# Conditional attention residual kernel: start-up products moved to split float32r operands, PE warm-up matmuls, and the Vector engine's per-chunk work re-cut into smaller pieces

A Trainium2 kernel in raw Bass, reviewed for correctness before it was run.

## The reference

~~~python
import numpy as np
import jax
import jax.numpy as jnp
def _softmax(x, axis=-1):
    return jax.nn.softmax(x, axis=axis)
def _gelu(x):
    return jax.nn.gelu(x, approximate=True)
def _silu(x):
    return jax.nn.silu(x)
def _sigmoid(x):
    return jax.nn.sigmoid(x)
def _layernorm(x, axis=-1, eps=1e-05):
    m = jnp.mean(x, axis=axis, keepdims=True)
    v = jnp.var(x, axis=axis, keepdims=True)
    return (x - m) / jnp.sqrt(v + eps)
def _scatter_add(tgt, idx, src, axis=0):
    return tgt.at[idx].add(src)
def _segment_sum(src, seg, n):
    return jax.ops.segment_sum(src, seg, n)
kernel_name = 'mk_cond_resid_d1_seqx_r2_7f8ea8'
def setup_inputs(seed: int=0):
    np.random.seed(seed)
    _w = jnp.asarray
    def _rec_inputs():
        import jax
        import jax.numpy as jnp
        _rk = jax.random.key(seed)
        x = -5.722e-05 + 0.9998 * jax.random.normal(jax.random.fold_in(_rk, 1), (2, 2048, 512), jnp.float32)
        _lenS = 2048 - jax.random.randint(jax.random.fold_in(_rk, 7), (2,), 0, max(1, 2048 // 4) + 1, jnp.int32)
        _lenS2 = 2048 - jax.random.randint(jax.random.fold_in(_rk, 8), (2,), 0, max(1, 2048 // 4) + 1, jnp.int32)
        cond_1024 = -0.0142567 + 1.00875 * jax.random.normal(jax.random.fold_in(_rk, 11), (2, 512), jnp.float32)
        return (x, cond_1024)
    x, cond_1024 = _rec_inputs()
    def _L0_cond_setup():
        import jax, jax.numpy as jnp
        import numpy as np
        MODEL_DIM = 512
        NUM_HEADS = 16
        HEAD_DIM = MODEL_DIM // NUM_HEADS
        BATCH = 16
        KEY_LEN = 2048
        key = jax.random.key(seed)
        ks = jax.random.split(key, 10)
        u = lambda k, shape: jax.random.uniform(k, shape, jnp.float32, -0.5, 0.5)
        return {'hidden_states': jax.random.normal(ks[0], (BATCH, 1, MODEL_DIM), jnp.float32), 'key_value_states': jax.random.normal(ks[1], (BATCH, KEY_LEN, MODEL_DIM), jnp.float32), 'Wq': u(ks[2], (MODEL_DIM, MODEL_DIM)), 'bq': u(ks[3], (MODEL_DIM,)), 'Wk': u(ks[4], (MODEL_DIM, MODEL_DIM)), 'bk': u(ks[5], (MODEL_DIM,)), 'Wv': u(ks[6], (MODEL_DIM, MODEL_DIM)), 'bv': u(ks[7], (MODEL_DIM,)), 'Wo': u(ks[8], (MODEL_DIM, MODEL_DIM)), 'bo': u(ks[9], (MODEL_DIM,))}
    _L0_cond_all = _L0_cond_setup()
    _L0_cond_in = {k: v for k, v in _L0_cond_all.items() if k in ('Wq', 'bq', 'Wk', 'bk', 'Wv', 'bv', 'Wo', 'bo')}
    del _L0_cond_all
    return {'x': x, 'cond_1024': cond_1024, 'L0_cond_Wq': _L0_cond_in['Wq'], 'L0_cond_bq': _L0_cond_in['bq'], 'L0_cond_Wk': _L0_cond_in['Wk'], 'L0_cond_bk': _L0_cond_in['bk'], 'L0_cond_Wv': _L0_cond_in['Wv'], 'L0_cond_bv': _L0_cond_in['bv'], 'L0_cond_Wo': _L0_cond_in['Wo'], 'L0_cond_bo': _L0_cond_in['bo']}
def reference(x, cond_1024, L0_cond_Wq, L0_cond_bq, L0_cond_Wk, L0_cond_bk, L0_cond_Wv, L0_cond_bv, L0_cond_Wo, L0_cond_bo):
    import jax
    import jax.numpy as jnp
    def _L0_cond_ref(hidden_states, key_value_states, Wq, bq, Wk, bk, Wv, bv, Wo, bo):
        import jax, jax.numpy as jnp
        import numpy as np
        MODEL_DIM = 512
        NUM_HEADS = 16
        HEAD_DIM = MODEL_DIM // NUM_HEADS
        BATCH = 16
        KEY_LEN = 2048
        B, K = (key_value_states.shape[0], key_value_states.shape[1])
        H, Dh = (NUM_HEADS, HEAD_DIM)
        q = hidden_states @ Wq.T + bq
        k = key_value_states @ Wk.T + bk
        v = key_value_states @ Wv.T + bv
        q = q.reshape(B, 1, H, Dh).transpose(0, 2, 1, 3)
        k = k.reshape(B, K, H, Dh).transpose(0, 2, 1, 3)
        v = v.reshape(B, K, H, Dh).transpose(0, 2, 1, 3)
        q = q / jnp.sqrt(jnp.asarray(Dh, q.dtype))
        scores = jnp.einsum('bhqd,bhkd->bhqk', q, k)[:, :, 0, :]
        attn = jnp.clip(scores, 0.0, 1.0)
        context = attn[..., None] * v
        context = context.transpose(0, 2, 1, 3).reshape(B, K, H * Dh)
        output = context @ Wo.T + bo
        return output
    x = x + _L0_cond_ref(cond_1024[:, None, :], x, L0_cond_Wq, L0_cond_bq, L0_cond_Wk, L0_cond_bk, L0_cond_Wv, L0_cond_bv, L0_cond_Wo, L0_cond_bo)
    return x
_drawn_inputs = setup_inputs
def setup_inputs(seed=0):
    import zlib
    import numpy as np
    out = dict(_drawn_inputs(seed))
    spreads = {}
    factors = {'L0_cond_bo': 5.945}
    for name, (base, spread) in spreads.items():
        noise = np.random.default_rng([zlib.crc32(name.encode()), seed]).standard_normal(out[name].shape)
        drawn = base * np.exp(spread * noise) if base else spread * noise
        out[name] = jnp.asarray(drawn.astype(out[name].dtype))
    for name, factor in factors.items():
        out[name] = (out[name] * factor).astype(out[name].dtype)
    return out
~~~

## The kernel before

This version passed the check below.

~~~python
from contextlib import ExitStack
import numpy as np
import concourse.bass as bass
from concourse import mybir
P = 128
BATCH = 2
LEN = 2048
D = 512
HEADS = 16
HEAD_DIM = D // HEADS
KT = D // P
MT = D // P
NT = D // P
ROWS = 512
PER_BATCH = LEN // ROWS
CHUNKS = BATCH * PER_BATCH
REP = P // HEADS
CHUNK = KT * ROWS
SCALE = float(HEAD_DIM) ** -0.5
ROW_HI, ROW_LO, ROW_SMALL = 0, HEADS, 2 * HEADS
C_SELECT = 0
C_SAME = C_SELECT + P
C_HEAD = C_SAME + P
C_LO = C_HEAD + HEADS
C_ALL = C_LO + 1
F32 = mybir.dt.float32
F32R = mybir.dt.float32r
ALU = mybir.AluOpType
ACT = mybir.ActivationFunctionType
def build(nc, x_t, wv_t, wo_t, wq_t, wk_t, cond_t, columns, constants, out_t):
    with ExitStack() as ctx:
        def sb(name, shape, dtype=F32):
            return ctx.enter_context(nc.sbuf_tensor(name, shape, dtype))
        def sem(name):
            return ctx.enter_context(nc.semaphore(name))
        x_all = sb("x_all", [P, CHUNKS * CHUNK])
        def staged(chunk):
            return x_all[:, chunk * CHUNK:(chunk + 1) * CHUNK].rearrange("p (t n) -> p t n", t=KT)
        wv_raw, wo_raw, wk_raw, wq_raw = (staged(c) for c in (4, 5, 6, 7))
        x_hi = sb("x_hi", [P, BATCH, KT, ROWS], F32R)
        x_lo = sb("x_lo", [P, BATCH, KT, ROWS], F32R)
        wv_hi = sb("wv_hi", [P, KT, D], F32R)
        wv_lo = sb("wv_lo", [P, KT, D], F32R)
        wo_hi = sb("wo_hi", [P, MT, D], F32R)
        wo_lo = sb("wo_lo", [P, MT, D], F32R)
        a_for_hi = sb("a_for_hi", [P, BATCH, KT, P], F32R)
        a_for_lo = sb("a_for_lo", [P, BATCH, KT, P], F32R)
        select = sb("select", [P, P], F32R)
        score_hi = sb("score_hi", [P, ROWS], F32R)
        score_parts = sb("score_parts", [P, ROWS], F32R)
        relu = sb("relu", [P, ROWS])
        attn = sb("attn", [P, ROWS])
        context = sb("context", [P, MT, ROWS])
        ctx_hi = sb("ctx_hi", [P, BATCH, MT, ROWS], F32R)
        ctx_lo = sb("ctx_lo", [P, BATCH, MT, ROWS], F32R)
        cond = sb("cond", [P, KT, BATCH])
        cols = sb("cols", [P, 4, MT])
        const = sb("const", [P, C_ALL])
        q_sum = sb("q_sum", [P, MT, BATCH])
        q_heads = sb("q_heads", [P, MT, BATCH, HEADS])
        bk_q = sb("bk_q", [P, MT, BATCH])
        c_score = sb("c_score", [P, BATCH])
        bq, bk, bv, bo = (cols[:, n, :] for n in range(4))
        def bank(name):
            return ctx.enter_context(nc.psum_tensor(name, [P, 512], F32))
        v_bank = [bank(f"v_bank{m}") for m in range(MT)]
        o_bank = [bank(f"o_bank{n}") for n in range(2)]
        s_bank = bank("s_bank")
        b_bank = bank("b_bank")
        q_psum = o_bank[0][:, 0:MT * BATCH].rearrange("p (m b) -> p m b", m=MT)
        c_psum = o_bank[0][:, 64:64 + BATCH]
        a_psum = o_bank[1][:, 0:KT * BATCH * HEADS].rearrange("p (k b h) -> p k b h", k=KT, b=BATCH)
        wv_loaded = [sem(f"wv_loaded{k}") for k in range(KT)]
        x0_loaded = [sem(f"x0_loaded{k}") for k in range(KT)]
        small_loaded = sem("small_loaded")
        wq_loaded = sem("wq_loaded")
        wk_loaded = sem("wk_loaded")
        wo_loaded = sem("wo_loaded")
        x_loaded = sem("x_loaded")
        stored = sem("stored")
        wv_hi_ready, wv_lo_ready = sem("wv_hi_ready"), sem("wv_lo_ready")
        wo_hi_ready, wo_lo_ready = sem("wo_hi_ready"), sem("wo_lo_ready")
        q_done, q_sum_ready, q_ready = sem("q_done"), sem("q_sum_ready"), sem("q_ready")
        a_done, c_done = sem("a_done"), sem("c_done")
        zeros_ready, a_hi_ready, a_ready = sem("zeros_ready"), sem("a_hi_ready"), sem("a_ready")
        c_ready, select_ready = sem("c_ready"), sem("select_ready")
        x0_hi_ready = sem("x0_hi_ready")
        x_hi_ready = sem("x_hi_ready")
        x_lo_ready = sem("x_lo_ready")
        score_done, score_hi_ready, score_parts_ready = sem("score_done"), sem("score_hi_ready"), sem("score_parts_ready")
        spread_done, relu_ready, attn_ready = sem("spread_done"), sem("relu_ready"), sem("attn_ready")
        v_done, context_ready = sem("v_done"), sem("context_ready")
        ctx_hi_ready, ctx_lo_ready = sem("ctx_hi_ready"), sem("ctx_lo_ready")
        o_done, out_ready = sem("o_done"), sem("out_ready")
        def wait(eng, semaphore, count):
            if not isinstance(count, int) or count > 0:
                eng.wait_ge(semaphore, count)
        def x_chunk(c, first=0, tiles=KT):
            return x_all[:, bass.ds(c * CHUNK + first * ROWS, tiles * ROWS)]
        block = ctx.enter_context(nc.Block())
        @block.sync
        def _(sp):
            def x0_and_wv(k):
                sp.dma_start(x_chunk(0, k, 1), x_t[0, :, k * ROWS:(k + 1) * ROWS]).then_inc(x0_loaded[k], 16)
                sp.dma_start(wv_raw[:, k, :], wv_t[:, k, :]).then_inc(wv_loaded[k], 16)
            x0_and_wv(0)
            for to, of in ((cond[:, :, :], cond_t), (cols[:, :, :], columns), (const[:, :], constants)):
                sp.dma_start(to, of).then_inc(small_loaded, 16)
            sp.dma_start(wq_raw, wq_t).then_inc(wq_loaded, 16)
            x0_and_wv(1)
            sp.dma_start(wk_raw, wk_t).then_inc(wk_loaded, 16)
            x0_and_wv(2)
            x0_and_wv(3)
            sp.dma_start(x_chunk(1), x_t[1]).then_inc(x_loaded, 16)
            sp.dma_start(wo_raw, wo_t).then_inc(wo_loaded, 16)
            sp.wait_ge(wv_lo_ready, KT)
            sp.wait_ge(wo_lo_ready, MT)
            sp.wait_ge(a_done, 1)
            with sp.Fori(2, CHUNKS) as c:
                sp.wait_ge(x_loaded, 16 * c - 16)
                sp.dma_start(x_chunk(c), x_t[bass.ds(c, 1)].rearrange("a p n -> (a p) n")).then_inc(x_loaded, 16)
            with sp.Fori(0, CHUNKS - 1) as c:
                sp.wait_ge(out_ready, NT * c + NT)
                sp.dma_start(out_t[bass.ds(c, 1)].rearrange("a p n -> (a p) n"), x_chunk(c)).then_inc(stored, 16)
            for n in range(NT):
                sp.wait_ge(out_ready, NT * (CHUNKS - 1) + n + 1)
                sp.dma_start(out_t[CHUNKS - 1, :, n * ROWS:(n + 1) * ROWS], x_chunk(CHUNKS - 1, n, 1)).then_inc(stored, 16)
            sp.wait_ge(stored, 16 * (CHUNKS - 1 + NT))
        @block.tensor
        def _(pe):
            def product(out, w_hi, w_lo, y_hi, y_lo, first, last):
                pe.matmul(out, w_hi, y_hi, start=first, stop=False)
                pe.matmul(out, w_hi, y_lo, start=False, stop=False)
                return pe.matmul(out, w_lo, y_hi, start=False, stop=last)
            def value_tile(b, m, k):
                at = slice(m * P, (m + 1) * P)
                return product(v_bank[m][:, :], wv_hi[:, k, at], wv_lo[:, k, at],
                               x_hi[:, b, k, :], x_lo[:, b, k, :], k == 0, k == KT - 1)
            def scores(c, b):
                wait(pe, x_lo_ready, KT * c + KT)
                wait(pe, score_parts_ready, c)
                for k in range(KT):
                    pe.matmul(s_bank[:, :], a_for_hi[:, b, k, :], x_hi[:, b, k, :], start=k == 0, stop=False)
                    mm = pe.matmul(s_bank[:, :], a_for_lo[:, b, k, :], x_lo[:, b, k, :], start=False, stop=k == KT - 1)
                mm.then_inc(score_done, 1)
            def values(c, b, m):
                wait(pe, context_ready, MT * (c - 1) + m + 1)
                for k in range(KT):
                    mm = value_tile(b, m, k)
                mm.then_inc(v_done, 1)
            def spread(c):
                wait(pe, score_parts_ready, c + 1)
                wait(pe, relu_ready, c)
                pe.matmul(b_bank[:, :], select[:, :], score_parts[:, :], start=True, stop=True).then_inc(spread_done, 1)
            def outputs(c, b):
                if isinstance(c, int) and c == 0:
                    pe.wait_ge(wo_lo_ready, MT)
                wait(pe, ctx_lo_ready, MT * c + MT)
                for n in range(NT):
                    wait(pe, out_ready, NT * c + n - 1)
                    at = slice(n * P, (n + 1) * P)
                    for m in range(MT):
                        mm = product(o_bank[n % 2][:, :], wo_hi[:, m, at], wo_lo[:, m, at],
                                     ctx_hi[:, b, m, :], ctx_lo[:, b, m, :], m == 0, m == MT - 1)
                    mm.then_inc(o_done, 1)
            def step(c, b):
                scores(c, b)
                values(c, b, 0)
                spread(c)
                for m in range(1, MT):
                    values(c, b, m)
                outputs(c - 1, 1 - b)
            def first_values(k):
                pe.wait_ge(x0_hi_ready, k + 1)
                pe.wait_ge(wv_hi_ready, k + 1)
                at = [slice(m * P, (m + 1) * P) for m in range(MT)]
                for m in range(MT):
                    pe.matmul(v_bank[m][:, :], wv_hi[:, k, at[m]], x_hi[:, 0, k, :], start=k == 0, stop=False)
                pe.wait_ge(x_lo_ready, k + 1)
                for m in range(MT):
                    pe.matmul(v_bank[m][:, :], wv_hi[:, k, at[m]], x_lo[:, 0, k, :], start=False, stop=False)
                pe.wait_ge(wv_lo_ready, k + 1)
                for m in range(MT):
                    mm = pe.matmul(v_bank[m][:, :], wv_lo[:, k, at[m]], x_hi[:, 0, k, :], start=False, stop=k == KT - 1)
                    if k == KT - 1:
                        mm.then_inc(v_done, 1)
            first_values(0)
            pe.wait_ge(wq_loaded, 16)
            pe.wait_ge(small_loaded, 48)
            for m in range(MT):
                for t in range(KT):
                    mm = pe.matmul(q_psum[:, m, :], wq_raw[:, t, m * P:(m + 1) * P], cond[:, t, :],
                                   start=t == 0, stop=t == KT - 1)
            mm.then_inc(q_done, 1)
            first_values(1)
            pe.wait_ge(wk_loaded, 16)
            pe.wait_ge(q_ready, 2)
            for k in range(KT):
                for m in range(MT):
                    mm = pe.matmul(a_psum[:, k, :, :], wk_raw[:, m, k * P:(k + 1) * P], q_heads[:, m, :, :],
                                   start=m == 0, stop=m == MT - 1)
            mm.then_inc(a_done, 1)
            for m in range(MT):
                mm = pe.matmul(c_psum, const[:, C_SAME:C_SAME + P], bk_q[:, m, :], start=m == 0, stop=m == MT - 1)
            mm.then_inc(c_done, 1)
            first_values(2)
            pe.wait_ge(a_ready, 2 * BATCH)
            scores(0, 0)
            first_values(3)
            pe.wait_ge(select_ready, 1)
            spread(0)
            pe.wait_ge(c_ready, 1)
            step(1, 1)
            with pe.Fori(0, PER_BATCH - 1) as i:
                for b in range(BATCH):
                    step(2 * i + 2 + b, b)
            outputs(CHUNKS - 1, 1)
        @block.scalar
        def _(act):
            for k in range(KT):
                act.wait_ge(x0_loaded[k], 16)
                nc.scalar.copy(x_hi[:, 0, k, :], x_chunk(0, k, 1)).then_inc(x0_hi_ready, 1)
                act.wait_ge(wv_loaded[k], 16)
                nc.scalar.copy(wv_hi[:, k, :], wv_raw[:, k, :]).then_inc(wv_hi_ready, 1)
            def hi_of_x(c, b):
                act.wait_ge(x_loaded, 16 * c)
                wait(act, v_done, MT * (c - 1))
                nc.scalar.copy(x_hi[:, b, :, :].rearrange("p k n -> p (k n)"), x_chunk(c)).then_inc(x_hi_ready, 1)
            def step(c, b):
                wait(act, score_done, c + 1)
                wait(act, score_parts_ready, c)
                nc.scalar.copy(score_hi[:, :], s_bank[:, :]).then_inc(score_hi_ready, 1)
                wait(act, spread_done, c + 1)
                wait(act, attn_ready, c)
                nc.scalar.activation(relu[:, :], b_bank[:, :], ACT.Relu, bias=c_score[:, b:b + 1]).then_inc(relu_ready, 1)
                for m in range(MT):
                    wait(act, context_ready, MT * c + m + 1)
                    if m == 0:
                        wait(act, o_done, NT * (c - 1))
                    nc.scalar.copy(ctx_hi[:, b, m, :], context[:, m, :]).then_inc(ctx_hi_ready, 1)
            hi_of_x(1, 1)
            act.wait_ge(c_ready, 1)
            step(0, 0)
            act.wait_ge(wo_loaded, 16)
            for m in range(MT):
                nc.scalar.copy(wo_hi[:, m, :], wo_raw[:, m, :]).then_inc(wo_hi_ready, 1)
            step(1, 1)
            with act.Fori(0, PER_BATCH - 1) as i:
                for b in range(BATCH):
                    hi_of_x(2 * i + 2 + b, b)
                    step(2 * i + 2 + b, b)
        @block.gpsimd
        def _(pool):
            nc.gpsimd.memset(a_for_hi[:, :, :, :].bitcast(F32), 0.0).then_inc(zeros_ready, 1)
            nc.gpsimd.memset(a_for_lo[:, :, :, :].bitcast(F32), 0.0).then_inc(zeros_ready, 1)
            pool.wait_ge(small_loaded, 48)
            nc.gpsimd.tensor_copy(select[:, :], const[:, C_SELECT:C_SELECT + P]).then_inc(select_ready, 1)
        @block.vector
        def _(dve):
            def lo_part(to, of, hi):
                return nc.vector.tensor_tensor(to, of, hi.bitcast(F32), ALU.subtract)
            def first_lo(k):
                dve.wait_ge(x0_hi_ready, k + 1)
                lo_part(x_lo[:, 0, k, :], x_chunk(0, k, 1), x_hi[:, 0, k, :]).then_inc(x_lo_ready, 1)
                dve.wait_ge(wv_hi_ready, k + 1)
                lo_part(wv_lo[:, k, :], wv_raw[:, k, :], wv_hi[:, k, :]).then_inc(wv_lo_ready, 1)
            first_lo(0)
            dve.wait_ge(q_done, 1)
            dve.wait_ge(small_loaded, 48)
            nc.vector.tensor_tensor(q_sum[:, :, :], q_psum, bq.unsqueeze(2).to_broadcast([P, MT, BATCH]),
                                    ALU.add).then_inc(q_sum_ready, 1)
            dve.wait_ge(q_sum_ready, 1)
            nc.vector.scalar_tensor_tensor(
                out=q_heads[:, :, :, :].rearrange("p m b h -> p (m b) h"),
                in0=q_sum[:, :, :].rearrange("p m b -> p (m b)").unsqueeze(2).to_broadcast([P, MT * BATCH, HEADS]),
                scalar=SCALE, in1=const[:, C_HEAD:C_HEAD + HEADS].unsqueeze(1).to_broadcast([P, MT * BATCH, HEADS]),
                op0=ALU.mult, op1=ALU.mult).then_inc(q_ready, 1)
            nc.vector.scalar_tensor_tensor(
                out=bk_q[:, :, :], in0=q_sum[:, :, :], scalar=SCALE,
                in1=bk.unsqueeze(2).to_broadcast([P, MT, BATCH]), op0=ALU.mult, op1=ALU.mult).then_inc(q_ready, 1)
            first_lo(1)
            dve.wait_ge(a_done, 1)
            dve.wait_ge(zeros_ready, 2)
            for b in range(BATCH):
                a = a_psum[:, :, b, :]
                hi = a_for_hi[:, b, :, ROW_HI:ROW_HI + HEADS]
                nc.vector.tensor_copy(hi, a).then_inc(a_hi_ready, 1)
                nc.vector.tensor_copy(a_for_hi[:, b, :, ROW_LO:ROW_LO + HEADS], a)
                nc.vector.tensor_copy(a_for_lo[:, b, :, ROW_HI:ROW_HI + HEADS], a)
                nc.vector.tensor_copy(a_for_lo[:, b, :, ROW_LO:ROW_LO + HEADS], a).then_inc(a_ready, 1)
                dve.wait_ge(a_hi_ready, b + 1)
                lo_part(a_for_hi[:, b, :, ROW_SMALL:ROW_SMALL + HEADS], a, hi).then_inc(a_ready, 1)
            first_lo(2)
            first_lo(3)
            dve.wait_ge(c_done, 1)
            nc.vector.tensor_copy(c_score[:, :], c_psum).then_inc(c_ready, 1)
            def split_scores(c):
                wait(dve, score_hi_ready, c + 1)
                wait(dve, spread_done, c)
                nc.vector.scalar_tensor_tensor(
                    out=score_parts[:, :], in0=score_hi[:, :].bitcast(F32), scalar=const[:, C_LO:C_LO + 1],
                    in1=s_bank[:, :], op0=ALU.mult, op1=ALU.add).then_inc(score_parts_ready, 1)
            def lo_of_context(c, b, m):
                wait(dve, ctx_hi_ready, MT * c + m + 1)
                lo_part(ctx_lo[:, b, m, :], context[:, m, :], ctx_hi[:, b, m, :]).then_inc(ctx_lo_ready, 1)
            def contexts(c, b):
                wait(dve, relu_ready, c + 1)
                nc.vector.tensor_scalar(attn[:, :], relu[:, :], 1.0, None, ALU.min).then_inc(attn_ready, 1)
                wait(dve, attn_ready, c + 1)
                for m in range(MT):
                    wait(dve, v_done, MT * c + m + 1)
                    nc.vector.scalar_tensor_tensor(
                        out=context[:, m, :], in0=v_bank[m][:, :], scalar=bv[:, m:m + 1], in1=attn[:, :],
                        op0=ALU.add, op1=ALU.mult).then_inc(context_ready, 1)
                    if m >= 1:
                        lo_of_context(c, b, m - 1)
                lo_of_context(c, b, MT - 1)
            def add_outputs(c):
                for n in range(NT):
                    wait(dve, o_done, NT * c + n + 1)
                    x_tile = x_chunk(c, n, 1)
                    nc.vector.scalar_tensor_tensor(
                        out=x_tile, in0=o_bank[n % 2][:, :], scalar=bo[:, n:n + 1], in1=x_tile,
                        op0=ALU.add, op1=ALU.add).then_inc(out_ready, 1)
            def lo_of_x(c, b):
                wait(dve, x_hi_ready, c)
                lo_part(x_lo[:, b, :, :], x_chunk(c), x_hi[:, b, :, :]).then_inc(x_lo_ready, KT)
            split_scores(0)
            lo_of_x(1, 1)
            contexts(0, 0)
            split_scores(1)
            for m in range(MT):
                dve.wait_ge(wo_hi_ready, m + 1)
                lo_part(wo_lo[:, m, :], wo_raw[:, m, :], wo_hi[:, m, :]).then_inc(wo_lo_ready, 1)
            contexts(1, 1)
            with dve.Fori(0, PER_BATCH - 1) as i:
                for b in range(BATCH):
                    c = 2 * i + 2 + b
                    lo_of_x(c, b)
                    add_outputs(c - 2)
                    split_scores(c)
                    contexts(c, b)
            add_outputs(CHUNKS - 2)
            add_outputs(CHUNKS - 1)
def constant_columns():
    const = np.zeros((P, C_ALL), np.float32)
    p = np.arange(P)
    head = p // REP
    for first in (ROW_HI, ROW_LO, ROW_SMALL):
        const[first:first + HEADS, C_SELECT:C_SELECT + P] = np.arange(HEADS)[:, None] == head[None, :]
    const[:, C_SAME:C_SAME + P] = head[:, None] == head[None, :]
    const[:, C_HEAD:C_HEAD + HEADS] = head[:, None] == np.arange(HEADS)[None, :]
    const[ROW_LO:ROW_LO + HEADS, C_LO] = -1.0
    return const
def by_value_tile(w):
    w = w.reshape(HEADS, MT, REP, *w.shape[1:])
    return np.moveaxis(w, 1, 2).reshape(P, MT, *w.shape[3:])
def kernel(x, cond_1024, L0_cond_Wq, L0_cond_bq, L0_cond_Wk, L0_cond_bk, L0_cond_Wv, L0_cond_bv, L0_cond_Wo,
           L0_cond_bo):
    import concourse.bacc as bacc
    from concourse.bass_utils import run_bass_kernel_spmd
    x, cond, Wq, bq, Wk, bk, Wv, bv, Wo, bo = (
        np.asarray(a) for a in (x, cond_1024, L0_cond_Wq, L0_cond_bq, L0_cond_Wk, L0_cond_bk, L0_cond_Wv,
                                L0_cond_bv, L0_cond_Wo, L0_cond_bo))
    def in_by_out(w):
        w = by_value_tile(w).reshape(P, MT, KT, P)
        return w.transpose(3, 2, 1, 0).reshape(P, KT, D)
    laid = {
        "x_t": x.reshape(BATCH, PER_BATCH, ROWS, KT, P).transpose(1, 0, 4, 3, 2).reshape(CHUNKS, P, CHUNK),
        "wv_t": in_by_out(Wv),
        "wo_t": by_value_tile(Wo.T),
        "wq_t": in_by_out(Wq),
        "wk_t": by_value_tile(Wk),
        "cond_t": cond.reshape(BATCH, KT, P).transpose(2, 1, 0),
        "columns": np.stack([by_value_tile(bq), by_value_tile(bk), by_value_tile(bv), bo.reshape(NT, P).T], axis=1),
        "constants": constant_columns(),
    }
    laid = {name: np.ascontiguousarray(a) for name, a in laid.items()}
    nc = bacc.Bacc("TRN2", target_bir_lowering=False, num_devices=1)
    ins = [nc.dram_tensor(name, a.shape, mybir.dt.from_np(a.dtype), kind="ExternalInput").ap()
           for name, a in laid.items()]
    out = nc.dram_tensor("out_t", (CHUNKS, P, CHUNK), F32, kind="ExternalOutput").ap()
    build(nc, *ins, out)
    r = run_bass_kernel_spmd(nc, [laid], core_ids=[0])
    out = r.results[0]["out_t"].reshape(PER_BATCH, BATCH, P, NT, ROWS)
    return out.transpose(1, 0, 4, 3, 2).reshape(BATCH, LEN, D)
~~~

## The change

The change speeds up the start of the kernel and evens out the Vector engine's work. The query and key-projection products now run as float32r matmuls on hi and lo parts of `Wq`, `Wk`, `cond` and `q_heads`, and the weight parts borrow `ctx_hi` and `ctx_lo`, which are idle at that point. Zero-valued bf16 matmuls warm the PE clock while the first loads arrive. The Vector engine's `contexts`, `add_outputs` and `lo_of_x` are broken into per-tile steps and interleaved, so that scores, context tiles and output additions reach the other engines sooner.

~~~diff
--- before.py
+++ after.py
@@ -15,8 +15,9 @@
 PER_BATCH = LEN // ROWS
 CHUNKS = BATCH * PER_BATCH
 REP = P // HEADS
 CHUNK = KT * ROWS
+WARM_UP = 9
 SCALE = float(HEAD_DIM) ** -0.5
 ROW_HI, ROW_LO, ROW_SMALL = 0, HEADS, 2 * HEADS
 C_SELECT = 0
 C_SAME = C_SELECT + P
@@ -52,13 +53,19 @@
         attn = sb("attn", [P, ROWS])
         context = sb("context", [P, MT, ROWS])
         ctx_hi = sb("ctx_hi", [P, BATCH, MT, ROWS], F32R)
         ctx_lo = sb("ctx_lo", [P, BATCH, MT, ROWS], F32R)
+        wq_hi, wq_lo = ctx_hi[:, 0, :, :], ctx_lo[:, 0, :, :]
+        wk_hi, wk_lo = ctx_hi[:, 1, :, :], ctx_lo[:, 1, :, :]
         cond = sb("cond", [P, KT, BATCH])
+        cond_parts = sb("cond_parts", [P, KT, 2, BATCH], F32R)
+        warm = context[:, 0, :].bitcast(mybir.dt.bfloat16)
         cols = sb("cols", [P, 4, MT])
         const = sb("const", [P, C_ALL])
         q_sum = sb("q_sum", [P, MT, BATCH])
-        q_heads = sb("q_heads", [P, MT, BATCH, HEADS])
+        q_heads = sb("q_heads", [P, MT, BATCH * HEADS])
+        q_heads_parts = sb("q_heads_parts", [P, MT, 2, BATCH * HEADS], F32R)
+        a_sum = sb("a_sum", [P, KT, BATCH, HEADS])
         bk_q = sb("bk_q", [P, MT, BATCH])
         c_score = sb("c_score", [P, BATCH])
         bq, bk, bv, bo = (cols[:, n, :] for n in range(4))
         def bank(name):
@@ -66,22 +73,28 @@
         v_bank = [bank(f"v_bank{m}") for m in range(MT)]
         o_bank = [bank(f"o_bank{n}") for n in range(2)]
         s_bank = bank("s_bank")
         b_bank = bank("b_bank")
-        q_psum = o_bank[0][:, 0:MT * BATCH].rearrange("p (m b) -> p m b", m=MT)
-        c_psum = o_bank[0][:, 64:64 + BATCH]
-        a_psum = o_bank[1][:, 0:KT * BATCH * HEADS].rearrange("p (k b h) -> p k b h", k=KT, b=BATCH)
+        q_psum = o_bank[0][:, 0:MT * 2 * BATCH].rearrange("p (m s b) -> p m s b", m=MT, s=2)
+        c_psum = o_bank[0][:, 64:64 + MT * BATCH].rearrange("p (m b) -> p m b", m=MT)
+        a_psum = o_bank[1][:, 0:KT * 2 * BATCH * HEADS].rearrange("p (k s n) -> p k s n", k=KT, s=2)
         wv_loaded = [sem(f"wv_loaded{k}") for k in range(KT)]
         x0_loaded = [sem(f"x0_loaded{k}") for k in range(KT)]
         small_loaded = sem("small_loaded")
-        wq_loaded = sem("wq_loaded")
-        wk_loaded = sem("wk_loaded")
+        wq_loaded = [sem(f"wq_loaded{k}") for k in range(KT)]
+        wk_loaded = [sem(f"wk_loaded{m}") for m in range(MT)]
         wo_loaded = sem("wo_loaded")
         x_loaded = sem("x_loaded")
         stored = sem("stored")
         wv_hi_ready, wv_lo_ready = sem("wv_hi_ready"), sem("wv_lo_ready")
         wo_hi_ready, wo_lo_ready = sem("wo_hi_ready"), sem("wo_lo_ready")
-        q_done, q_sum_ready, q_ready = sem("q_done"), sem("q_sum_ready"), sem("q_ready")
+        warm_ready = sem("warm_ready")
+        wq_hi_ready, wq_lo_ready = sem("wq_hi_ready"), sem("wq_lo_ready")
+        wk_hi_ready, wk_lo_ready = sem("wk_hi_ready"), sem("wk_lo_ready")
+        cond_hi_ready, cond_ready = sem("cond_hi_ready"), sem("cond_ready")
+        q_done, q_half_ready, q_sum_ready, q_scaled = sem("q_done"), sem("q_half_ready"), sem("q_sum_ready"), sem("q_scaled")
+        q_hi_ready, q_ready = sem("q_hi_ready"), sem("q_ready")
+        a_half_ready, a_sum_ready = sem("a_half_ready"), sem("a_sum_ready")
         a_done, c_done = sem("a_done"), sem("c_done")
         zeros_ready, a_hi_ready, a_ready = sem("zeros_ready"), sem("a_hi_ready"), sem("a_ready")
         c_ready, select_ready = sem("c_ready"), sem("select_ready")
         x0_hi_ready = sem("x0_hi_ready")
@@ -103,20 +116,23 @@
             def x0_and_wv(k):
                 sp.dma_start(x_chunk(0, k, 1), x_t[0, :, k * ROWS:(k + 1) * ROWS]).then_inc(x0_loaded[k], 16)
                 sp.dma_start(wv_raw[:, k, :], wv_t[:, k, :]).then_inc(wv_loaded[k], 16)
             x0_and_wv(0)
+            x0_and_wv(1)
             for to, of in ((cond[:, :, :], cond_t), (cols[:, :, :], columns), (const[:, :], constants)):
                 sp.dma_start(to, of).then_inc(small_loaded, 16)
-            sp.dma_start(wq_raw, wq_t).then_inc(wq_loaded, 16)
-            x0_and_wv(1)
-            sp.dma_start(wk_raw, wk_t).then_inc(wk_loaded, 16)
+            for k in range(KT):
+                sp.dma_start(wq_raw[:, k, :], wq_t[:, k, :]).then_inc(wq_loaded[k], 16)
+            for m in range(MT):
+                sp.dma_start(wk_raw[:, m, :], wk_t[:, m, :]).then_inc(wk_loaded[m], 16)
             x0_and_wv(2)
             x0_and_wv(3)
             sp.dma_start(x_chunk(1), x_t[1]).then_inc(x_loaded, 16)
             sp.dma_start(wo_raw, wo_t).then_inc(wo_loaded, 16)
             sp.wait_ge(wv_lo_ready, KT)
             sp.wait_ge(wo_lo_ready, MT)
-            sp.wait_ge(a_done, 1)
+            sp.wait_ge(wk_lo_ready, MT)
+            sp.wait_ge(wq_lo_ready, KT)
             with sp.Fori(2, CHUNKS) as c:
                 sp.wait_ge(x_loaded, 16 * c - 16)
                 sp.dma_start(x_chunk(c), x_t[bass.ds(c, 1)].rearrange("a p n -> (a p) n")).then_inc(x_loaded, 16)
             with sp.Fori(0, CHUNKS - 1) as c:
@@ -183,29 +199,38 @@
                 for m in range(MT):
                     mm = pe.matmul(v_bank[m][:, :], wv_lo[:, k, at[m]], x_hi[:, 0, k, :], start=False, stop=k == KT - 1)
                     if k == KT - 1:
                         mm.then_inc(v_done, 1)
+            def small_product(out, w_hi, w_lo, y_parts, first, last):
+                pe.matmul(out, w_hi, y_parts, start=first, stop=False)
+                return pe.matmul(out[:, 0, :], w_lo, y_parts[:, 0, :], start=False, stop=last)
+            pe.wait_ge(warm_ready, 1)
+            for _ in range(WARM_UP):
+                pe.matmul(b_bank[:, :], warm[:, 0:P], warm[:, 0:ROWS], start=True, stop=True)
             first_values(0)
-            pe.wait_ge(wq_loaded, 16)
-            pe.wait_ge(small_loaded, 48)
-            for m in range(MT):
-                for t in range(KT):
-                    mm = pe.matmul(q_psum[:, m, :], wq_raw[:, t, m * P:(m + 1) * P], cond[:, t, :],
-                                   start=t == 0, stop=t == KT - 1)
+            first_values(1)
+            pe.wait_ge(cond_ready, 1)
+            pe.wait_ge(wq_hi_ready, KT)
+            pe.wait_ge(wq_lo_ready, KT)
+            for m in range(MT):
+                at = slice(m * P, (m + 1) * P)
+                for k in range(KT):
+                    mm = small_product(q_psum[:, m, :, :], wq_hi[:, k, at], wq_lo[:, k, at], cond_parts[:, k, :, :],
+                                       k == 0, k == KT - 1)
             mm.then_inc(q_done, 1)
-            first_values(1)
-            pe.wait_ge(wk_loaded, 16)
-            pe.wait_ge(q_ready, 2)
+            pe.wait_ge(q_ready, 1)
+            pe.wait_ge(wk_hi_ready, MT)
+            pe.wait_ge(wk_lo_ready, MT)
             for k in range(KT):
-                for m in range(MT):
-                    mm = pe.matmul(a_psum[:, k, :, :], wk_raw[:, m, k * P:(k + 1) * P], q_heads[:, m, :, :],
-                                   start=m == 0, stop=m == MT - 1)
+                at = slice(k * P, (k + 1) * P)
+                for m in range(MT):
+                    mm = small_product(a_psum[:, k, :, :], wk_hi[:, m, at], wk_lo[:, m, at], q_heads_parts[:, m, :, :],
+                                       m == 0, m == MT - 1)
             mm.then_inc(a_done, 1)
-            for m in range(MT):
-                mm = pe.matmul(c_psum, const[:, C_SAME:C_SAME + P], bk_q[:, m, :], start=m == 0, stop=m == MT - 1)
-            mm.then_inc(c_done, 1)
+            pe.matmul(c_psum, const[:, C_SAME:C_SAME + P], bk_q[:, :, :], start=True, stop=True).then_inc(c_done, 1)
             first_values(2)
-            pe.wait_ge(a_ready, 2 * BATCH)
+            pe.wait_ge(x_lo_ready, KT)
+            pe.wait_ge(a_ready, 3 * BATCH)
             scores(0, 0)
             first_values(3)
             pe.wait_ge(select_ready, 1)
             spread(0)
@@ -216,13 +241,23 @@
                     step(2 * i + 2 + b, b)
             outputs(CHUNKS - 1, 1)
         @block.scalar
         def _(act):
-            for k in range(KT):
+            def first_hi(k):
                 act.wait_ge(x0_loaded[k], 16)
                 nc.scalar.copy(x_hi[:, 0, k, :], x_chunk(0, k, 1)).then_inc(x0_hi_ready, 1)
                 act.wait_ge(wv_loaded[k], 16)
                 nc.scalar.copy(wv_hi[:, k, :], wv_raw[:, k, :]).then_inc(wv_hi_ready, 1)
+            first_hi(0)
+            first_hi(1)
+            for k in range(KT):
+                act.wait_ge(wq_loaded[k], 16)
+                nc.scalar.copy(wq_hi[:, k, :], wq_raw[:, k, :]).then_inc(wq_hi_ready, 1)
+            for m in range(MT):
+                act.wait_ge(wk_loaded[m], 16)
+                nc.scalar.copy(wk_hi[:, m, :], wk_raw[:, m, :]).then_inc(wk_hi_ready, 1)
+            first_hi(2)
+            first_hi(3)
             def hi_of_x(c, b):
                 act.wait_ge(x_loaded, 16 * c)
                 wait(act, v_done, MT * (c - 1))
                 nc.scalar.copy(x_hi[:, b, :, :].rearrange("p k n -> p (k n)"), x_chunk(c)).then_inc(x_hi_ready, 1)
@@ -263,38 +298,59 @@
                 dve.wait_ge(x0_hi_ready, k + 1)
                 lo_part(x_lo[:, 0, k, :], x_chunk(0, k, 1), x_hi[:, 0, k, :]).then_inc(x_lo_ready, 1)
                 dve.wait_ge(wv_hi_ready, k + 1)
                 lo_part(wv_lo[:, k, :], wv_raw[:, k, :], wv_hi[:, k, :]).then_inc(wv_lo_ready, 1)
+            nc.vector.memset(context[:, 0, :], 0.0).then_inc(warm_ready, 1)
             first_lo(0)
+            first_lo(1)
+            dve.wait_ge(small_loaded, 48)
+            nc.vector.tensor_copy(cond_parts[:, :, 0, :], cond[:, :, :]).then_inc(cond_hi_ready, 1)
+            dve.wait_ge(cond_hi_ready, 1)
+            lo_part(cond_parts[:, :, 1, :], cond[:, :, :], cond_parts[:, :, 0, :]).then_inc(cond_ready, 1)
+            for k in range(KT):
+                dve.wait_ge(wq_hi_ready, k + 1)
+                lo_part(wq_lo[:, k, :], wq_raw[:, k, :], wq_hi[:, k, :]).then_inc(wq_lo_ready, 1)
             dve.wait_ge(q_done, 1)
-            dve.wait_ge(small_loaded, 48)
-            nc.vector.tensor_tensor(q_sum[:, :, :], q_psum, bq.unsqueeze(2).to_broadcast([P, MT, BATCH]),
-                                    ALU.add).then_inc(q_sum_ready, 1)
+            nc.vector.tensor_tensor(q_sum[:, :, :], q_psum[:, :, 0, :], bq.unsqueeze(2).to_broadcast([P, MT, BATCH]),
+                                    ALU.add).then_inc(q_half_ready, 1)
+            dve.wait_ge(q_half_ready, 1)
+            nc.vector.tensor_tensor(q_sum[:, :, :], q_sum[:, :, :], q_psum[:, :, 1, :], ALU.add).then_inc(q_sum_ready, 1)
             dve.wait_ge(q_sum_ready, 1)
             nc.vector.scalar_tensor_tensor(
-                out=q_heads[:, :, :, :].rearrange("p m b h -> p (m b) h"),
+                out=q_heads[:, :, :].rearrange("p m (b h) -> p (m b) h", b=BATCH),
                 in0=q_sum[:, :, :].rearrange("p m b -> p (m b)").unsqueeze(2).to_broadcast([P, MT * BATCH, HEADS]),
                 scalar=SCALE, in1=const[:, C_HEAD:C_HEAD + HEADS].unsqueeze(1).to_broadcast([P, MT * BATCH, HEADS]),
-                op0=ALU.mult, op1=ALU.mult).then_inc(q_ready, 1)
+                op0=ALU.mult, op1=ALU.mult).then_inc(q_scaled, 1)
             nc.vector.scalar_tensor_tensor(
                 out=bk_q[:, :, :], in0=q_sum[:, :, :], scalar=SCALE,
-                in1=bk.unsqueeze(2).to_broadcast([P, MT, BATCH]), op0=ALU.mult, op1=ALU.mult).then_inc(q_ready, 1)
-            first_lo(1)
+                in1=bk.unsqueeze(2).to_broadcast([P, MT, BATCH]), op0=ALU.mult, op1=ALU.mult)
+            dve.wait_ge(q_scaled, 1)
+            nc.vector.tensor_copy(q_heads_parts[:, :, 0, :], q_heads[:, :, :]).then_inc(q_hi_ready, 1)
+            dve.wait_ge(q_hi_ready, 1)
+            lo_part(q_heads_parts[:, :, 1, :], q_heads[:, :, :], q_heads_parts[:, :, 0, :]).then_inc(q_ready, 1)
+            for m in range(MT):
+                dve.wait_ge(wk_hi_ready, m + 1)
+                lo_part(wk_lo[:, m, :], wk_raw[:, m, :], wk_hi[:, m, :]).then_inc(wk_lo_ready, 1)
+            first_lo(2)
             dve.wait_ge(a_done, 1)
+            a_flat = a_sum[:, :, :, :].rearrange("p k b h -> p k (b h)")
+            nc.vector.tensor_copy(a_flat, a_psum[:, :, 0, :]).then_inc(a_half_ready, 1)
+            dve.wait_ge(a_half_ready, 1)
+            nc.vector.tensor_tensor(a_flat, a_flat, a_psum[:, :, 1, :], ALU.add).then_inc(a_sum_ready, 1)
+            dve.wait_ge(a_sum_ready, 1)
             dve.wait_ge(zeros_ready, 2)
             for b in range(BATCH):
-                a = a_psum[:, :, b, :]
-                hi = a_for_hi[:, b, :, ROW_HI:ROW_HI + HEADS]
-                nc.vector.tensor_copy(hi, a).then_inc(a_hi_ready, 1)
-                nc.vector.tensor_copy(a_for_hi[:, b, :, ROW_LO:ROW_LO + HEADS], a)
-                nc.vector.tensor_copy(a_for_lo[:, b, :, ROW_HI:ROW_HI + HEADS], a)
-                nc.vector.tensor_copy(a_for_lo[:, b, :, ROW_LO:ROW_LO + HEADS], a).then_inc(a_ready, 1)
-                dve.wait_ge(a_hi_ready, b + 1)
-                lo_part(a_for_hi[:, b, :, ROW_SMALL:ROW_SMALL + HEADS], a, hi).then_inc(a_ready, 1)
-            first_lo(2)
+                twice = a_sum[:, :, b, :].unsqueeze(2).to_broadcast([P, KT, 2, HEADS])
+                for to in (a_for_hi, a_for_lo):
+                    nc.vector.tensor_copy(to[:, b, :, ROW_HI:ROW_LO + HEADS].rearrange("p k (s h) -> p k s h", s=2),
+                                          twice).then_inc(a_ready, 1)
+                dve.wait_ge(a_ready, 3 * b + 1)
+                lo_part(a_for_hi[:, b, :, ROW_SMALL:ROW_SMALL + HEADS], a_sum[:, :, b, :],
+                        a_for_hi[:, b, :, ROW_HI:ROW_HI + HEADS]).then_inc(a_ready, 1)
             first_lo(3)
             dve.wait_ge(c_done, 1)
-            nc.vector.tensor_copy(c_score[:, :], c_psum).then_inc(c_ready, 1)
+            nc.vector.tensor_reduce(c_score[:, :], c_psum.rearrange("p m b -> p b m"), mybir.AxisListType.X,
+                                    ALU.add).then_inc(c_ready, 1)
             def split_scores(c):
                 wait(dve, score_hi_ready, c + 1)
                 wait(dve, spread_done, c)
                 nc.vector.scalar_tensor_tensor(
@@ -302,47 +358,63 @@
                     in1=s_bank[:, :], op0=ALU.mult, op1=ALU.add).then_inc(score_parts_ready, 1)
             def lo_of_context(c, b, m):
                 wait(dve, ctx_hi_ready, MT * c + m + 1)
                 lo_part(ctx_lo[:, b, m, :], context[:, m, :], ctx_hi[:, b, m, :]).then_inc(ctx_lo_ready, 1)
-            def contexts(c, b):
+            def clip_scores(c):
                 wait(dve, relu_ready, c + 1)
                 nc.vector.tensor_scalar(attn[:, :], relu[:, :], 1.0, None, ALU.min).then_inc(attn_ready, 1)
                 wait(dve, attn_ready, c + 1)
-                for m in range(MT):
-                    wait(dve, v_done, MT * c + m + 1)
-                    nc.vector.scalar_tensor_tensor(
-                        out=context[:, m, :], in0=v_bank[m][:, :], scalar=bv[:, m:m + 1], in1=attn[:, :],
-                        op0=ALU.add, op1=ALU.mult).then_inc(context_ready, 1)
-                    if m >= 1:
-                        lo_of_context(c, b, m - 1)
-                lo_of_context(c, b, MT - 1)
-            def add_outputs(c):
-                for n in range(NT):
-                    wait(dve, o_done, NT * c + n + 1)
-                    x_tile = x_chunk(c, n, 1)
-                    nc.vector.scalar_tensor_tensor(
-                        out=x_tile, in0=o_bank[n % 2][:, :], scalar=bo[:, n:n + 1], in1=x_tile,
-                        op0=ALU.add, op1=ALU.add).then_inc(out_ready, 1)
-            def lo_of_x(c, b):
+            def context_tile(c, b, m):
+                wait(dve, v_done, MT * c + m + 1)
+                nc.vector.scalar_tensor_tensor(
+                    out=context[:, m, :], in0=v_bank[m][:, :], scalar=bv[:, m:m + 1], in1=attn[:, :],
+                    op0=ALU.add, op1=ALU.mult).then_inc(context_ready, 1)
+                if m >= 1:
+                    lo_of_context(c, b, m - 1)
+                if m == MT - 1:
+                    lo_of_context(c, b, m)
+            def step(c, b):
+                split_scores(c)
+                clip_scores(c)
+                for m in range(MT):
+                    context_tile(c, b, m)
+            def add_output(c, n):
+                wait(dve, o_done, NT * c + n + 1)
+                x_tile = x_chunk(c, n, 1)
+                nc.vector.scalar_tensor_tensor(
+                    out=x_tile, in0=o_bank[n % 2][:, :], scalar=bo[:, n:n + 1], in1=x_tile,
+                    op0=ALU.add, op1=ALU.add).then_inc(out_ready, 1)
+            def lo_of_x(c, b, first, tiles):
                 wait(dve, x_hi_ready, c)
-                lo_part(x_lo[:, b, :, :], x_chunk(c), x_hi[:, b, :, :]).then_inc(x_lo_ready, KT)
+                lo_part(x_lo[:, b, first:first + tiles, :], x_chunk(c, first, tiles),
+                        x_hi[:, b, first:first + tiles, :]).then_inc(x_lo_ready, tiles)
             split_scores(0)
-            lo_of_x(1, 1)
-            contexts(0, 0)
+            lo_of_x(1, 1, 0, KT)
+            clip_scores(0)
+            context_tile(0, 0, 0)
+            context_tile(0, 0, 1)
             split_scores(1)
+            context_tile(0, 0, 2)
+            context_tile(0, 0, 3)
             for m in range(MT):
                 dve.wait_ge(wo_hi_ready, m + 1)
                 lo_part(wo_lo[:, m, :], wo_raw[:, m, :], wo_hi[:, m, :]).then_inc(wo_lo_ready, 1)
-            contexts(1, 1)
+            clip_scores(1)
+            for m in range(MT):
+                context_tile(1, 1, m)
             with dve.Fori(0, PER_BATCH - 1) as i:
                 for b in range(BATCH):
                     c = 2 * i + 2 + b
-                    lo_of_x(c, b)
-                    add_outputs(c - 2)
-                    split_scores(c)
-                    contexts(c, b)
-            add_outputs(CHUNKS - 2)
-            add_outputs(CHUNKS - 1)
+                    add_output(c - 2, 0)
+                    lo_of_x(c, b, 0, KT // 2)
+                    add_output(c - 2, 1)
+                    lo_of_x(c, b, KT // 2, KT // 2)
+                    for n in range(2, NT):
+                        add_output(c - 2, n)
+                    step(c, b)
+            for c in (CHUNKS - 2, CHUNKS - 1):
+                for n in range(NT):
+                    add_output(c, n)
 def constant_columns():
     const = np.zeros((P, C_ALL), np.float32)
     p = np.arange(P)
     head = p // REP
~~~

## The check

The check is the build for the chip, then a run in the instruction-level simulator with its race detector on. The run must end, and the outputs must be finite and agree with the reference within bounds. The ways it can end:

A. it passes
B. a data race: two accesses to the same memory (SBUF, PSUM or DRAM) that nothing orders, a PSUM bank conflict among them
C. a semaphore race: a wait that different increments can meet, or an increment or clear that is not ordered with a wait and can change what the wait sees
D. deadlock or hang: instructions wait on each other for ever, whether the build finds the cycle, the simulator stops, or the run times out
E. NaN or inf turns up in an output or on the way
F. wrong values: finite, but they differ from the reference by more than the check allows
G. a read of memory that was never written or still holds another tile's data, or an access out of bounds
H. the build refuses the kernel: no space, an operand or instruction that the hardware rules do not allow, or a check of the builder such as low-precision accumulation
I. the chip stops the program with an error

## The review, before the run

**Vector against Scalar order around chunks 0 and 1 (least trusted).** The Vector prologue now runs `split_scores(0)`, `lo_of_x(1, 1, 0, KT)`, `clip_scores(0)`, `context_tile(0, 0, 0)`, `context_tile(0, 0, 1)`, `split_scores(1)`, `context_tile(0, 0, 2)`, `context_tile(0, 0, 3)`.

- `split_scores(1)` begins with `wait(dve, score_hi_ready, c + 1)`, so it needs `score_hi_ready` at 2.
- The only increment is ScalarE's copy of `s_bank` into `score_hi`, one per ACT `step`. The second one belongs to `step(1, 1)`.
- The ACT block's `step` is not in the diff. `step(0, 0)` still ends with `for m in range(MT): wait(act, context_ready, MT * c + m + 1)`, which needs `context_ready` at 1, 2, 3 and 4 before ACT moves on.
- When Vector reaches `split_scores(1)`, it has issued two context tiles, so `context_ready` is 2. ACT passes m = 0 and m = 1, then waits for 3.
- The third increment is in `context_tile(0, 0, 2)`, behind `split_scores(1)` in Vector's stream.

Vector therefore waits for ACT's `step(1, 1)`, and ACT waits in `step(0, 0)` for Vector's third tile. No other engine increments either semaphore. PE can finish `scores(1, 1)`, but its `score_done` does not help, because ACT is not at that wait. The old order ran all of `contexts(0, 0)` before `split_scores(1)` and had no such cycle.

**Main loop.** There `step` runs split, clip and all four tiles of the same chunk, which agrees with ACT's order. The output additions for c − 2 come first and depend on PE work already released. Only the prologue closes a cycle.

**Reuse of `ctx_hi` and `ctx_lo` for weight parts.** PE reads `wq_hi`, `wq_lo`, `wk_hi` and `wk_lo` before `a_done`. Vector waits for `a_done` before any context tile, and ACT writes `ctx_hi` only after `context_ready`. Safe.

**Staging chunks 4 to 7.** PE no longer reads the raw weights. SP waits for all four `wv_lo_ready`, `wo_lo_ready`, `wk_lo_ready` and `wq_lo_ready`. Each lo part follows its hi copy, so both readers are finished. Safe.

**`warm` in `context[:, 0, :]`.** Vector's memset is ordered by `warm_ready`. The first rewrite of the tile waits for `v_done`, which PE raises after the warm-up. `b_bank` is restarted by `spread(0)`. Safe.

**PSUM.** `q_psum` uses columns 0–15 of `o_bank[0]`, `c_psum` columns 64–71, and `a_psum` 256 columns of `o_bank[1]`. Groups sharing a bank are sequential. A new `start` clears written-bits and leaves finished data, as the Trainium skill's page "PSUM — Partial Sum Buffer" states. The c matmul into `o_bank[0]` follows `q_ready`, so Vector's reads there are finished. The s = 1 columns never see `stop=True`, but their bits are set by the first matmul and their sums are complete. Each Vector add takes only one PSUM input.

**Counts.** `a_ready` gets three increments per batch, and PE waits for `3 * BATCH` = 6. The inner `3 * b + 1` names the `a_for_hi` copy. `x_lo_ready` gains 4 per chunk, as 1 + 1 + 1 + 1, 4 or 2 + 2. `q_ready` is 1, and `bk_q` precedes that increment in Vector order. All agree.

**Start-up order.** ACT, Vector and PE agree through `first_values(3)`. `first_lo(2)` precedes the `a_done` wait, and `first_lo(3)` feeds PE's `x_lo_ready` wait without needing later PE work.

**Shapes, space, numerics.** SBUF is about 188 KiB per partition. The dropped lo × lo terms are small. `c_score` reduces m as the innermost dimension. The width-changing `bitcast` and the positional `tensor_reduce` arguments are the only builder doubts.

Chances: A 2%, B 2%, C 1%, D 90%, E 0.5%, F 1%, G 0.5%, H 2.5%, I 0.5%.

Forecast: D

## The result

The version deadlocked.

~~~text
DeadlockException: Deadlock detected!
simulate(): machine quiescent with 11 timeline(s) still parked — deadlock:
  core 0 I-1256: parked on SemWait { wait: SyncWait { sync_type: semaphore, id: 96, ant_name: Some("barrier_Pool_Activation_PE_DVE_SP_gather"), wait_mode: sem_ge_imm, wait_value: Some(4), wait_reg: None }, receive_overhead_ns: 8 }
  core 0 I-318: parked on SemWait { wait: SyncWait { sync_type: semaphore, id: 151, ant_name: Some("score_parts_ready"), wait_mode: sem_ge_imm, wait_value: Some(2), wait_reg: None }, receive_overhead_ns: 12 }
  core 0 I-76: parked on SemWait { wait: SyncWait { sync_type: semaphore, id: 123, ant_name: Some("wo_lo_ready"), wait_mode: sem_ge_imm, wait_value: Some(4), wait_reg: None }, receive_overhead_ns: 0 }
  core 0 I-791: parked on SemWait { wait: SyncWait { sync_type: semaphore, id: 156, ant_name: Some("context_ready"), wait_mode: sem_ge_imm, wait_value: Some(3), wait_reg: None }, receive_overhead_ns: 8 }
  core 0 I-793: parked on DeviceAcquire { device: Engine { engine: Activation, component: WAIT_STAGE }, role: OTHER, parts: DeviceParts { mask: 65535, mode: 0 } }
  core 0 I-795: parked on DeviceAcquire { device: Engine { engine: Activation, component: WAIT_STAGE }, role: OTHER, parts: DeviceParts { mask: 65535, mode: 0 } }
  core 0 I-796: parked on DeviceAcquire { device: Engine { engine: Activation, component: WAIT_STAGE }, role: OTHER, parts: DeviceParts { mask: 65535, mode: 0 } }
  core 0 I-797: parked on DeviceAcquire { device: Engine { engine: Activation, component: WAIT_STAGE }, role: OTHER, parts: DeviceParts { mask: 65535, mode: 0 } }
  core 0 I-798: parked on DeviceAcquire { device: Engine { engine: Activation, component: WAIT_STAGE }, role: OTHER, parts: DeviceParts { mask: 65535, mode: 0 } }
  core 0 I-800: parked on DeviceAcquire { device: Engine { engine: Activation, component: WAIT_STAGE }, role: OTHER, parts: DeviceParts { mask: 65535, mode: 0 } }
  core 0 I-990: parked on SemWait { wait: SyncWait { sync_type: semaphore, id: 150, ant_name: Some("score_hi_ready"), wait_mode: sem_ge_imm, wait_value: Some(2), wait_reg: None }, receive_overhead_ns: 11 }
  Core 0: DVE waits for ACT, ACT waits for DVE.
  The program has branches, so an instruction said to be still to come may never run.
  Core 0: DVE is stuck at I-990 (EventSemaphore, just before kernel.py:356): score_hi_ready (Sem150) is 1 and must be >= 2. ACT I-801 (TensorCopy, kernel.py:267) would add 1, but comes 7 instructions after I-791, where ACT is stuck; 2 more instructions would add to it.
[cut]
~~~

## The repair

A later version passed the same check. Against the failing version:

~~~diff
--- before.py
+++ after.py
@@ -261,29 +261,41 @@
                 act.wait_ge(x_loaded, 16 * c)
                 wait(act, v_done, MT * (c - 1))
                 nc.scalar.copy(x_hi[:, b, :, :].rearrange("p k n -> p (k n)"), x_chunk(c)).then_inc(x_hi_ready, 1)
-            def step(c, b):
+            def round_scores(c):
                 wait(act, score_done, c + 1)
                 wait(act, score_parts_ready, c)
                 nc.scalar.copy(score_hi[:, :], s_bank[:, :]).then_inc(score_hi_ready, 1)
+            def relu_scores(c, b):
                 wait(act, spread_done, c + 1)
                 wait(act, attn_ready, c)
                 nc.scalar.activation(relu[:, :], b_bank[:, :], ACT.Relu, bias=c_score[:, b:b + 1]).then_inc(relu_ready, 1)
-                for m in range(MT):
-                    wait(act, context_ready, MT * c + m + 1)
-                    if m == 0:
-                        wait(act, o_done, NT * (c - 1))
-                    nc.scalar.copy(ctx_hi[:, b, m, :], context[:, m, :]).then_inc(ctx_hi_ready, 1)
+            def hi_of_context(c, b, m):
+                wait(act, context_ready, MT * c + m + 1)
+                if m == 0:
+                    wait(act, o_done, NT * (c - 1))
+                nc.scalar.copy(ctx_hi[:, b, m, :], context[:, m, :]).then_inc(ctx_hi_ready, 1)
             hi_of_x(1, 1)
+            round_scores(0)
             act.wait_ge(c_ready, 1)
-            step(0, 0)
+            relu_scores(0, 0)
+            hi_of_context(0, 0, 0)
+            round_scores(1)
+            for m in range(1, MT):
+                hi_of_context(0, 0, m)
             act.wait_ge(wo_loaded, 16)
             for m in range(MT):
                 nc.scalar.copy(wo_hi[:, m, :], wo_raw[:, m, :]).then_inc(wo_hi_ready, 1)
-            step(1, 1)
+            relu_scores(1, 1)
+            for m in range(MT):
+                hi_of_context(1, 1, m)
             with act.Fori(0, PER_BATCH - 1) as i:
                 for b in range(BATCH):
-                    hi_of_x(2 * i + 2 + b, b)
-                    step(2 * i + 2 + b, b)
+                    c = 2 * i + 2 + b
+                    hi_of_x(c, b)
+                    round_scores(c)
+                    relu_scores(c, b)
+                    for m in range(MT):
+                        hi_of_context(c, b, m)
         @block.gpsimd
         def _(pool):
             nc.gpsimd.memset(a_for_hi[:, :, :, :].bitcast(F32), 0.0).then_inc(zeros_ready, 1)
~~~

## Which parts matter

Each of these was run through the same check:

- only the part of the repair at lines 268 to 268 (from `wait(act, spread_done, c + 1)`) of the failing version: deadlocked, as before

## Why

The change re-cut the Vector prologue but left the ScalarE program's per-chunk order alone. The two engines' orders then contradicted each other.

**Vector, in code order:** `clip_scores(0)`, `context_tile(0, 0, 0)`, `context_tile(0, 0, 1)`, `split_scores(1)`, `context_tile(0, 0, 2)`, `context_tile(0, 0, 3)`. Each `context_tile` adds 1 to `context_ready`, so it stands at 2 when Vector reaches `split_scores(1)`.

**ScalarE, in code order:** `step(0, 0)`, the four `wo_hi` copies, then `step(1, 1)`. Inside `step(0, 0)` come one `score_hi` copy, the Relu, and four `ctx_hi` copies, each behind `wait(act, context_ready, MT * c + m + 1)`. The second `score_hi` copy is in `step(1, 1)`, after all of these.

**The cycle:**
- Vector at `split_scores(1)` runs `wait(dve, score_hi_ready, c + 1)` with c = 1 and needs 2. The semaphore is 1, from `step(0, 0)`.
- ScalarE in `step(0, 0)` passes m = 0 and m = 1. At m = 2 it needs `context_ready` at 4·0 + 2 + 1 = 3.
- The third `context_ready` increment stands after `split_scores(1)` on Vector. The second `score_hi_ready` increment stands after the m = 2 wait on ScalarE.

**The message agrees.** I-791 is parked on `context_ready` with `wait_value: Some(3)`, and I-990 on `score_hi_ready` with `Some(2)`. The tool says ACT I-801 would add 1 and two more instructions would add to it. The ScalarE code holds four `score_hi` copies: `step(0, 0)`, `step(1, 1)` and two in the loop body. With one done, I-801 is the copy of `step(1, 1)`.

The other waits follow from the cycle. PE is in `step(1, 1)` at `spread(1)`, which needs `score_parts_ready` at 2 from the blocked `split_scores(1)`. SP waits for `wo_lo_ready` at 4, which Vector issues after tile 3. The barrier wait belongs to an engine that has finished, most likely Pool, since the other four are accounted for.

**What removes it.** The repair splits `step` into `round_scores`, `relu_scores` and `hi_of_context`, and calls `round_scores(1)` right after `hi_of_context(0, 0, 0)`. In `round_scores(1)` ScalarE raises `score_hi_ready` to 2 after waiting only for `score_done` at 2 and `score_parts_ready` at 1. PE can supply the first: `scores(1, 1)` needs `x_lo_ready` at 8, which `lo_of_x(1, 1, 0, KT)` supplies earlier. Vector gets past `split_scores(1)`, issues tiles 2 and 3, and ScalarE's m = 2 wait is met. This is a cure: the orders agree, and no wait was dropped. `score_parts_ready` at 1 still guards the reuse of `score_hi`.

**What does not matter to the cycle.** The loop body calls the new functions in the old order. Moving `act.wait_ge(c_ready, 1)` behind `round_scores(0)` lets an early copy start sooner. The later `relu_scores(1, 1)` and the `hi_of_context(1, 1, m)` loop are the rest of the old `step(1, 1)` in its old place.

**The partial run.** The part at line 268 alone still deadlocked. That part appears to be the inserted `def relu_scores(c, b):` line. If so, nothing calls that function and `relu_ready` would never rise, so this may be a different deadlock; its message is not shown. The run shows only that this part of the repair does not pass by itself; it does not test a split whose pieces are still called in the old order.

**Not settled by runs.** By the counts, `round_scores(1)` could also stand after `hi_of_context(0, 0, 1)`, but not after m = 2 (not run). Moving Vector's `split_scores(1)` back behind `context_tile(0, 0, 3)` would restore the earlier order of those pieces and should also break the cycle (not run).

## On a chip

Yes: the two engines would wait on each other's semaphore for ever and the execute would end in a timeout. The skill page on debugging Trainium hangs lists an unsatisfiable set of semaphore waits as a cause of a kernel hang, and the PSUM page says the ScalarE and VectorE queues are strict FIFO, so neither engine can reach its later increment. No run on a chip is shown.

## The review in hindsight

The review named the exact cycle. The deciding step was to set the new Vector order against code outside the diff: "The ACT block's `step` is not in the diff. `step(0, 0)` still ends with `for m in range(MT): wait(act, context_ready, MT * c + m + 1)`". It then counted `context_ready` as 2 at `split_scores(1)` against ScalarE's need for 3. The tool reports that same pair of waits, `context_ready` for 3 on ScalarE and `score_hi_ready` for 2 on Vector.

It also said rightly that PE could finish `scores(1, 1)` without helping; the report has PE parked further on, at the `score_parts_ready` wait for 2 in `spread(1)`.

One step was left unsaid. Vector reaches `split_scores(1)` only after `context_tile(0, 0, 1)` runs `lo_of_context(0, 0, 0)`, which waits for `ctx_hi_ready` at 1. ScalarE gives that at m = 0, so the conclusion holds.

The areas it called safe in the weight staging, the PSUM layout and the other counts were left unchanged by the repair, and the repaired version passed the check.

## What to carry to other kernels

When one engine's stream is re-cut or interleaved, write out the streams of every engine it exchanges semaphores with, including those the diff does not touch, and compare the order of paired waits and increments. For each moved wait, count what its supplier needs before its increment, and check that none of those increments now stands behind the moved wait. Pay special attention to an unrolled prologue: here the loop kept a consistent order and only the prologue closed a cycle. Splitting a function while its pieces are still called in the old order leaves such a cycle in place; the order of the waits and increments on one of the engines has to change.
